# A change to a kernel

A Trainium2 kernel in raw Bass. Each change is traced through the code before it is run; then its result is given, and at the end why.

## The inputs

From the reference program:

~~~python
kernel_name = 'mk_adj_resnorm_d4_adj_512_1c36ef'
~~~

The reference program's inputs, by name, type and shape:

~~~text
x: float32 [128, 128, 512]
adj: float32 [128, 128]
L0_gnn_b: float32 [128]
L1_gnn_W: float32 [512, 512]
L1_gnn_a: float32 [1024, 1]
L1_gnn_beta: float32 [1]
L2_gnn_weight: float32 [512, 512]
L2_gnn_bias: float32 [512]
L3_gnn_Wq: float32 [512, 512]
L3_gnn_bq: float32 [512]
L3_gnn_Wk: float32 [512, 512]
L3_gnn_bk: float32 [512]
L3_gnn_Wv: float32 [512, 512]
L3_gnn_bv: float32 [512]
~~~

## The kernel

This version passes the check below. Parts that the changes do not touch are left out, as marked.

~~~python
from contextlib import ExitStack
import concourse.bass as bass
from concourse import mybir
F32 = mybir.dt.float32
F32R = mybir.dt.float32r
ALU = mybir.AluOpType
ACT = mybir.ActivationFunctionType
AX = mybir.AxisListType
GRAPHS, NODES, FEATS = 128, 128, 512
P = 128
KC = FEATS // P
HEAD = 64
GROUP = 2
BUFS = 2 * GROUP
CHUNKS = KC // GROUP
TILES = 2 * GROUP
EPS = 1e-5
SLOPE = 0.2
SCALE = 1.0 / 8.0
MASKED = -1.0e9 / SCALE
HEAD_ROWS = (slice(0, HEAD), slice(HEAD, P))
L_LOAD = -3
L_EDGE = 0
L_ATT = 1
L_GAT = 2
L_GCN = 3
L_TR = 4
L_V = 5
L_QK = GROUP + 4
L_PV = L_QK + 1
WARM = -(-(L_PV + 2) // BUFS) * BUFS
LOOP_END = WARM + (GRAPHS + L_LOAD - WARM) // BUFS * BUFS
SLOTS = GRAPHS + L_PV
class Slot:
    def __init__(self, base, offset):
        self.base, self.offset = base, offset
    def on(self, lag):
        return not isinstance(self.base, int) or 0 <= self.base + self.offset - lag < GRAPHS
    def first(self, lag):
        return isinstance(self.base, int) and self.base + self.offset == lag
    def graph(self, lag):
        return self.base + (self.offset - lag)
    def buf(self, lag, count):
        return (self.offset - lag) % count
    def part(self, lag):
        return (self.offset - lag) % GROUP
    def wait(self, eng, sem, lag, ago=0):
        value = self.base + (self.offset - lag - ago + 1)
        if not isinstance(self.base, int):
            eng.wait_ge(sem, value)
        elif min(value, GRAPHS) > 0:
            eng.wait_ge(sem, min(value, GRAPHS))
    def wait_last(self, eng, *jobs):
        for sem, lag, ago in jobs:
            if Slot(self.base, self.offset - ago).on(lag):
                Slot(self.base, self.offset - ago).wait(eng, sem, lag)
                return
def slots(eng, emit):
    for s in range(WARM):
        emit(Slot(s - s % BUFS, s % BUFS))
    with eng.Fori(0, (LOOP_END - WARM) // BUFS) as turn:
        for c in range(BUFS):
            emit(Slot(turn * BUFS + WARM, c))
    for s in range(LOOP_END, SLOTS):
        emit(Slot(s - s % BUFS, s % BUFS))
def graph_layers_kernel(nc, x, adj, l0_b, l1_w, l1_a, l1_beta, l2_w, l2_bias,
                        wq, bq, wk, bk, wv, bv, out):
    ctx = ExitStack()
    with ctx:
        def sb(name, shape, dt=F32):
            return ctx.enter_context(nc.sbuf_tensor(name, shape, dt))
        def sem(name):
            return ctx.enter_context(nc.semaphore(name))
# ... lines 74 to 84 left out
        qb_col = sb("qb_col", [P, KC])
        kb_col = sb("kb_col", [P, KC])
        half_neg = sb("half_neg", [P, 1])
        eps_col = sb("eps_col", [P, 1])
        u1 = sb("u1", [P, FEATS])
        u2 = sb("u2", [P, FEATS])
        bias2 = sb("bias2", [P, FEATS])
        bv_row = sb("bv_row", [P, FEATS])
# ... lines 93 to 97 left out
        x3 = sb("x3", [P, 2, FEATS])
        x4 = sb("x4", [P, BUFS, FEATS])
        e1 = sb("e1", [P, FEATS])
        r1 = sb("r1", [P, 2, FEATS])
        r2 = sb("r2", [P, FEATS])
        y1_hi, y1_lo = sb("y1_hi", [P, FEATS], F32R), sb("y1_lo", [P, FEATS], F32R)
        y2_hi, y2_lo = sb("y2_hi", [P, FEATS], F32R), sb("y2_lo", [P, FEATS], F32R)
        xt_hi = sb("xt_hi", [P, KC, BUFS, P], F32R)
        xt_lo = sb("xt_lo", [P, KC, BUFS, P], F32R)
        q_hi, q_lo = (sb(f"q_{n}", [P, CHUNKS, GROUP * P], F32R) for n in ("hi", "lo"))
        k_hi, k_lo = (sb(f"k_{n}", [P, CHUNKS, GROUP, 2, P], F32R) for n in ("hi", "lo"))
        v_sb = sb("v_sb", [P, BUFS, FEATS])
        probs = sb("probs", [P, 2, CHUNKS, TILES, P])
        probs_t = sb("probs_t", [P, CHUNKS, TILES, P])
        o_norm = sb("o_norm", [P, GROUP, CHUNKS * P])
        out_sb = sb("out_sb", [P, GROUP, FEATS])
        z0 = sb("z0", [P, 2, P])
        att_e = sb("att_e", [P, 2, P])
        att_p = sb("att_p", [P, 2, P])
# ... lines 117 to 119 left out
        s1_col = sb("s1_col", [P, 4])
        s2_col = sb("s2_col", [P, 4])
        att_max = sb("att_max", [P, 2])
        att_nmax = sb("att_nmax", [P, 2])
        att_sum = sb("att_sum", [P, 2])
# ... lines 125 to 130 left out
        mv = {n: sb(f"mv_{n}", [P, 2, 2 * k]) for n, k in (("0", 1), ("1", 1), ("2", 1), ("3", GROUP))}
        ve = {n: sb(f"ve_{n}", [P, k]) for n, k in (("0", 1), ("1", 1), ("2", 1), ("3", GROUP))}
        rs = {n: sb(f"rs_{n}", [P, 2, k]) for n, k in (("0", 1), ("1", 1), ("2", 1), ("3", GROUP))}
        sc_max = sb("sc_max", [P, CHUNKS, TILES])
        sc_nmax = sb("sc_nmax", [P, CHUNKS, TILES])
        sc_sum = sb("sc_sum", [P, 2, CHUNKS * TILES])
        sc_inv = sb("sc_inv", [P, CHUNKS * TILES])
        rot = [ctx.enter_context(nc.psum_tensor(f"rot{n}", [P, 512], F32)) for n in range(4)]
        score_bank = [ctx.enter_context(nc.psum_tensor(f"score{n}", [P, 512], F32)) for n in range(2)]
        s2_bank = ctx.enter_context(nc.psum_tensor("s2_bank", [P, 512], F32))
        att_bank = ctx.enter_context(nc.psum_tensor("att_bank", [P, 512], F32))
        def q_bank(c):
            return rot[0][:, c * GROUP * P:(c + 1) * GROUP * P]
        def k_bank(c, rows):
            return rot[2][rows, c * GROUP * P:(c + 1) * GROUP * P].rearrange("p (g n) -> p g n", g=GROUP)
        stage = [probs[:, :, :, :, :].rearrange("p a b t n -> p (a b t n)").rearrange("p (k n) -> p k n", k=KC),
# ... lines 147 to 152 left out
        adj_hi_done, x_hi_done, x_lo_done = sem("adj_hi_done"), sem("x_hi_done"), sem("x_lo_done")
        ident_zero, ident_done, consts_done = sem("ident_zero"), sem("ident_done"), sem("consts_done")
# ... lines 155 to 157 left out
        out_stored = [sem(f"out_stored{n}") for n in range(GROUP)]
        (s2_mm, q_mm, y1_mm, k_mm, pt0_mm, pt1_mm, att_t_mm, z1_mm, y2_mm, pv_mm, edge_mm, score_mm,
         z2_mm, xt_mm, v_mm) = (sem(n) for n in (
            "s2_mm", "q_mm", "y1_mm", "k_mm", "pt0_mm", "pt1_mm", "att_t_mm", "z1_mm", "y2_mm",
            "pv_mm", "edge_mm", "score_mm", "z2_mm", "xt_mm", "v_mm"))
        (z0_done, q_hi_done, y1_hi_done, att_exp, k_hi_done, pt0_done, att_t_done, e1_done,
         y2_hi_done, score_exp, xt_hi_done, v_done) = (sem(n) for n in (
            "z0_done", "q_hi_done", "y1_hi_done", "att_exp", "k_hi_done", "pt0_done", "att_t_done",
            "e1_done", "y2_hi_done", "score_exp", "xt_hi_done", "v_done"))
        (q_lo_done, k_lo_done, lrelu_done, att_max_done, att_nmax_done, y1_lo_done, att_inv_done, att_n_done,
         pt1_done, r1_done, y2_lo_done, o_norm_done, inv_done, edge_max_done, edge_c_done,
         edge_m_done, edge_d_done, masked_done, score_max_done, score_nmax_done, x1_done, dots_done,
         x2_done, r2_done, xt_lo_done, x3_done, out_done) = (sem(n) for n in (
            "q_lo_done", "k_lo_done", "lrelu_done", "att_max_done", "att_nmax_done", "y1_lo_done",
            "att_inv_done", "att_n_done", "pt1_done", "r1_done", "y2_lo_done",
            "o_norm_done", "inv_done", "edge_max_done", "edge_c_done", "edge_m_done", "edge_d_done",
            "masked_done", "score_max_done", "score_nmax_done", "x1_done", "dots_done", "x2_done",
            "r2_done", "xt_lo_done", "x3_done", "out_done"))
        st_done = {n: sem(f"st_done{n}") for n in "0123"}
        mv_done = {n: sem(f"mv_done{n}") for n in "0123"}
        ve_done = {n: sem(f"ve_done{n}") for n in "0123"}
        rs_done = {n: sem(f"rs_done{n}") for n in "0123"}
        (e1m_done, r1_sum_done, x2b_done, x4_init, x4_done) = (sem(n) for n in (
            "e1m_done", "r1_sum_done", "x2b_done", "x4_init", "x4_done"))
        w_order = ["w1", "w2", "wv", "wq", "wk"]
        w_dram = {"w1": l1_w, "w2": l2_w, "wq": wq, "wk": wk, "wv": wv}
        N_CONST = 10
        block = ctx.enter_context(nc.Block())
        @block.sync
        def _(sp):
            def load(graph, buf):
                sp.dma_start(x_in[:, buf, :], x[bass.ds(graph, 1), :, :].rearrange("b i c -> i (b c)"))\
                  .then_inc(x_loaded[buf], 16)
            for dst, src in ((adj_sb[:, :], adj),
                             (b0_col[:, :], l0_b.rearrange("(p o) -> p o", o=1)),
                             (beta_col[:, :], l1_beta.rearrange("(p o) -> p o", o=1).to_broadcast([P, 1])),
                             (a_rows, l1_a.rearrange("(t n) o -> o t n", t=2).to_broadcast([P, 2, FEATS])),
                             (qb_col[:, :], bq.rearrange("(k p) -> p k", p=P)),
                             (kb_col[:, :], bk.rearrange("(k p) -> p k", p=P)),
                             (bias2[:, :], l2_bias.rearrange("(o n) -> o n", o=1).to_broadcast([P, FEATS])),
                             (bv_row[:, :], bv.rearrange("(o n) -> o n", o=1).to_broadcast([P, FEATS]))):
                sp.dma_start(dst, src, allow_slow_non_contiguous=True).then_inc(const_in, 16)
            for n in range(-L_LOAD):
                load(n, n % 4)
                if n < 2:
                    sp.dma_start(stage[n], w_dram[w_order[n]].rearrange("(k p) n -> p k n", p=P))\
                      .then_inc(w_in[n], 16)
            def emit(slot):
                if slot.on(L_LOAD):
                    buf = slot.buf(L_LOAD, 4)
                    slot.wait(sp, x_lo_done, L_LOAD, 4)
                    slot.wait(sp, x1_done, L_LOAD, 4)
                    load(slot.graph(L_LOAD), buf)
                for n in range(2, len(w_order)):
                    if slot.first(n - 1):
                        sp.wait_ge(w_lo_done, n - 1)
                        sp.dma_start(stage[n % 2], w_dram[w_order[n]].rearrange("(k p) n -> p k n", p=P))\
                          .then_inc(w_in[n % 2], 16)
                if slot.on(L_PV) and slot.part(L_PV) == GROUP - 1:
                    slot.wait(sp, out_done, L_PV)
                    for g in range(GROUP):
                        sp.dma_start(out[bass.ds(slot.graph(L_PV + GROUP - 1 - g), 1), :, :].rearrange("b i c -> i (b c)"),
                                     out_sb[:, g, :]).then_inc(out_stored[g], 16)
            slots(sp, emit)
            for g in range(GROUP):
                sp.wait_ge(out_stored[g], 16 * GRAPHS // GROUP)
        @block.gpsimd
        def _(pool):
            pool.memset(ident[:, :], 0.0).then_inc(ident_zero, 1)
            pool.memset(half_neg[:, :], -0.5).then_inc(ident_zero, 1)
            pool.memset(eps_col[:, :], EPS).then_inc(ident_zero, 1)
            pool.wait_ge(ident_zero, 3)
            for k in (k_hi, k_lo):
                pool.memset(k[:, :, :, :, :].bitcast(F32), 0.0).then_inc(k_zero, 1)
            pool.affine_select(out=ident[:, :], in_=ident[:, :], compare_op=ALU.not_equal, fill=1.0,
                               base=0, pattern=[[-1, P]], channel_multiplier=1).then_inc(ident_done, 1)
            def inv_std(slot, n, lag, count=1):
                add_eps(slot, n, lag, count)
                power(slot, n, lag, count)
            def add_eps(slot, n, lag, count=1):
                slot.wait(pool, mv_done[n], lag)
                var = mv[n][:, slot.buf(lag, 2) if count == 1 else 0, :].rearrange("p (g t) -> p g t", t=2)[:, :, 1]
                pool.tensor_tensor(ve[n][:, :], var, eps_col[:, 0:1].to_broadcast([P, count]), ALU.add)\
                    .then_inc(ve_done[n], count)
            def power(slot, n, lag, count=1):
                slot.wait(pool, ve_done[n], lag)
                pool.tensor_tensor(rs[n][:, slot.buf(lag, 2) if count == 1 else 0, :], ve[n][:, :],
                                   half_neg[:, 0:1].to_broadcast([P, count]), ALU.pow)\
                    .then_inc(rs_done[n], count)
            def emit(slot):
                if slot.on(L_V):
                    slot.wait(pool, x3_done, L_V)
                    slot.wait(pool, out_done, L_V, BUFS)
                    pool.tensor_tensor(x4[:, slot.buf(L_V, BUFS), :], x3[:, slot.buf(L_V, 2), :],
                                       bv_row[:, :], ALU.add).then_inc(x4_init, 1)
                if slot.on(L_GCN):
                    slot.wait(pool, x2_done, L_GCN)
                    slot.wait(pool, r2_done, L_GCN, 1)
                    pool.tensor_tensor(x2b[:, :], x2[:, slot.buf(L_GCN, 2), :], bias2[:, :], ALU.add)\
                        .then_inc(x2b_done, 1)
                if slot.on(L_EDGE):
                    slot.wait(pool, x_hi_done, L_EDGE)
                    slot.wait(pool, edge_mm, L_EDGE, 1)
                    pool.tensor_tensor(x_lo[:, :], x_in[:, slot.buf(L_EDGE, 4), :], x_hi[:, :].bitcast(F32),
                                       ALU.subtract).then_inc(x_lo_done, 1)
                if slot.on(L_GAT):
                    slot.wait(pool, e1_done, L_GAT)
                if slot.on(L_EDGE):
                    add_eps(slot, "0", L_EDGE)
                if slot.on(L_GAT):
                    b2 = slot.buf(L_GAT, 2)
                    pool.tensor_scalar(e1[:, :], e1[:, :], 1.0, -1.0, ALU.min, ALU.add)\
                        .then_inc(e1m_done, 1)
                if slot.on(L_EDGE):
                    power(slot, "0", L_EDGE)
                if slot.on(L_GAT):
                    slot.wait(pool, e1m_done, L_GAT)
                    slot.wait(pool, r1_done, L_GAT)
                    pool.tensor_tensor(r1[:, b2, :], r1[:, b2, :], e1[:, :], ALU.add)\
                        .then_inc(r1_sum_done, 1)
                if slot.on(L_PV):
                    k, first = slot.part(L_PV), slot.buf(L_PV, BUFS) // GROUP * GROUP
                    slot.wait(pool, o_norm_done, L_PV)
                    if k == 0:
                        slot.wait(pool, x4_init, L_PV - (GROUP - 1))
                    res = x4[:, first:first + GROUP, k * CHUNKS * P:(k + 1) * CHUNKS * P]
                    pool.tensor_tensor(res, res, o_norm[:, :, :], ALU.add).then_inc(x4_done, 1)
                if slot.on(L_GAT):
                    inv_std(slot, "1", L_GAT)
                if slot.on(L_GCN):
                    inv_std(slot, "2", L_GCN)
                if slot.on(L_PV) and slot.part(L_PV) == GROUP - 1:
                    inv_std(slot, "3", L_PV, GROUP)
            slots(pool, emit)
        @block.scalar
        def _(act):
            def split_weight(n):
                act.wait_ge(w_in[n % 2], 16 * (n // 2 + 1))
                act.activation(weights[w_order[n]][0][:, :, :], stage[n % 2], ACT.Copy).then_inc(w_hi_done, 1)
            act.wait_ge(k_zero, 2)
            act.wait_ge(setup_mm, 1)
            act.activation(adj_t_hi[:, :], att_bank[:, 0:P], ACT.Copy).then_inc(adj_hi_done, 1)
            def biased(dst, src, bias):
                return act.activation(dst, src, ACT.Identity, bias=bias)
            def emit(slot):
                if Slot(slot.base, slot.offset - 1).on(L_V):
# ... lines 304 to 306 left out
                    act.activation(v_sb[:, slot.buf(lag, BUFS), :], rot[3][:, :], ACT.Copy)\
                        .then_inc(v_done, 1)
                if slot.on(L_QK):
                    slot.wait(act, q_mm, L_QK)
                    slot.wait(act, score_mm, L_QK, 1)
                    for c in range(CHUNKS):
                        chunk = slot.part(L_QK) * CHUNKS + c
                        ins = biased(q_hi[:, c, :], q_bank(c), qb_col[:, chunk:chunk + 1])
                    ins.then_inc(q_hi_done, 1)
                if slot.on(L_GAT):
                    slot.wait(act, z1_mm, L_GAT, 1)
                    slot.wait(act, y1_mm, L_GAT)
                    act.activation(y1_hi[:, :], rot[1][:, :], ACT.Copy).then_inc(y1_hi_done, 1)
                if slot.on(L_EDGE):
                    b4 = slot.buf(L_EDGE, 4)
                    act.wait_ge(x_loaded[b4], (slot.graph(L_EDGE) - b4) * 4 + 16)
                    slot.wait(act, edge_mm, L_EDGE, 1)
                    slot.wait(act, x_lo_done, L_EDGE, 1)
                    act.activation(x_hi[:, :], x_in[:, b4, :], ACT.Copy).then_inc(x_hi_done, 1)
                if slot.on(L_ATT):
                    b2, b4 = slot.buf(L_ATT, 2), slot.buf(L_ATT, 4)
                    slot.wait(act, s2_mm, L_ATT)
                    slot.wait(act, lrelu_done, L_ATT, 2)
                    act.activation(z0[:, b2, :], s2_bank[:, 0:P], ACT.Identity,
                                   bias=s1_col[:, b4:b4 + 1]).then_inc(z0_done, 1)
                if slot.on(L_ATT):
                    slot.wait(act, att_nmax_done, L_ATT)
                    slot.wait(act, att_n_done, L_ATT, 2)
                    act.activation(att_p[:, b2, :], att_e[:, b2, :], ACT.Exp, bias=att_nmax[:, b2:b2 + 1],
                                   accum_out=att_sum[:, b2:b2 + 1]).then_inc(att_exp, 1)
                if slot.on(L_QK):
                    slot.wait(act, k_mm, L_QK)
                    for c in range(CHUNKS):
                        chunk = slot.part(L_QK) * CHUNKS + c
                        for h, rows in enumerate(HEAD_ROWS):
                            ins = biased(k_hi[rows, c, :, h, :], k_bank(c, rows), kb_col[rows, chunk:chunk + 1])
                    ins.then_inc(k_hi_done, 1)
                if slot.on(L_PV):
                    slot.wait(act, pt0_mm, L_PV)
                    slot.wait(act, pv_mm, L_PV, 1)
# ... lines 347 to 351 left out
                if slot.on(L_GAT):
                    slot.wait(act, z1_mm, L_GAT)
                    slot.wait(act, r1_sum_done, L_GAT, 1)
                    act.activation(e1[:, :], rot[1][:, :], ACT.Exp).then_inc(e1_done, 1)
                if slot.on(L_GCN):
                    slot.wait(act, z2_mm, L_GCN, 1)
# ... lines 358 to 388 left out
        def _(dve):
# ... lines 390 to 413 left out
            def split_weight(n):
                dve.wait_ge(w_hi_done, n + 1)
                dve.tensor_tensor(weights[w_order[n]][1][:, :, :], stage[n % 2],
                                  weights[w_order[n]][0][:, :, :].bitcast(F32), ALU.subtract)\
                   .then_inc(w_lo_done, 1)
            def biased_low(dst, src, bias, high):
                return dve.scalar_tensor_tensor(out=dst, in0=src, scalar=bias, in1=high.bitcast(F32),
                                                op0=ALU.add, op1=ALU.subtract)
            def statistics(n, src, g=0):
                dve.bn_stats(st[n][:, 6 * g:6 * g + 6], src).then_inc(st_done[n], 1)
            def aggregate(n, par, count=1):
                for g in range(count):
                    dve.bn_aggr(mv[n][:, par, 2 * g:2 * g + 2], st[n][:, 6 * g:6 * g + 6])\
                       .then_inc(mv_done[n], 1)
            def emit(slot):
                if slot.on(L_GAT):
                    slot.wait(dve, y1_hi_done, L_GAT)
                    dve.tensor_tensor(y1_lo[:, :], rot[1][:, :], y1_hi[:, :].bitcast(F32), ALU.subtract)\
                        .then_inc(y1_lo_done, 1)
                if slot.on(L_QK):
                    slot.wait(dve, q_hi_done, L_QK)
                    for c in range(CHUNKS):
                        chunk = slot.part(L_QK) * CHUNKS + c
                        ins = biased_low(q_lo[:, c, :], q_bank(c), qb_col[:, chunk:chunk + 1], q_hi[:, c, :])
                    ins.then_inc(q_lo_done, 1)
                if slot.on(L_ATT):
                    a2 = slot.buf(L_ATT, 2)
                    slot.wait(dve, z0_done, L_ATT)
                    slot.wait(dve, att_exp, L_ATT, 2)
                    dve.scalar_tensor_tensor(out=att_e[:, a2, :], in0=z0[:, a2, :], scalar=SLOPE,
                                             in1=z0[:, a2, :], op0=ALU.mult, op1=ALU.max)\
                        .then_inc(lrelu_done, 1)
                    slot.wait(dve, lrelu_done, L_ATT)
                if slot.on(L_EDGE):
                    b4 = slot.buf(L_EDGE, 4)
                    dve.wait_ge(x_loaded[b4], (slot.graph(L_EDGE) - b4) * 4 + 16)
                    statistics("0", x_in[:, b4, :])
                if slot.on(L_ATT):
# ... lines 452 to 456 left out
                if slot.on(L_ATT):
                    slot.wait(dve, att_max_done, L_ATT)
                    dve.tensor_scalar(att_nmax[:, a2:a2 + 1], att_max[:, a2:a2 + 1], -1.0, None, ALU.mult)\
                        .then_inc(att_nmax_done, 1)
                if slot.on(L_EDGE):
                    aggregate("0", slot.buf(L_EDGE, 2))
                if slot.on(L_ATT):
                    slot.wait(dve, att_exp, L_ATT)
                    dve.reciprocal(att_inv[:, a2:a2 + 1], att_sum[:, a2:a2 + 1]).then_inc(att_inv_done, 1)
                    slot.wait(dve, att_inv_done, L_ATT)
                    slot.wait(dve, att_t_mm, L_ATT, 2)
                    dve.scalar_tensor_tensor(out=att_n[:, a2, :], in0=att_p[:, a2, :],
                                             scalar=att_inv[:, a2:a2 + 1], in1=beta_i[:, :],
                                             op0=ALU.mult, op1=ALU.add).then_inc(att_n_done, 1)
                if slot.on(L_QK):
                    slot.wait(dve, k_hi_done, L_QK)
                    for c in range(CHUNKS):
                        chunk = slot.part(L_QK) * CHUNKS + c
                        for h, rows in enumerate(HEAD_ROWS):
                            ins = biased_low(k_lo[rows, c, :, h, :], k_bank(c, rows),
                                             kb_col[rows, chunk:chunk + 1], k_hi[rows, c, :, h, :])
                    ins.then_inc(k_lo_done, 1)
                if slot.on(L_PV):
                    par = slot.buf(L_PV, 2)
                    slot.wait(dve, score_exp, L_PV)
                    slot.wait(dve, o_norm_done, L_PV, 1)
                    dve.reciprocal(sc_inv[:, :], sc_sum[:, par, :]).then_inc(inv_done, 1)
                if slot.on(L_GAT):
                    g2, g4 = slot.buf(L_GAT, 2), slot.buf(L_GAT, 4)
                    slot.wait(dve, e1_done, L_GAT)
                    slot.wait(dve, x2_done, L_GAT, 2)
                    dve.scalar_tensor_tensor(out=r1[:, g2, :], in0=rot[1][:, :], scalar=0.0,
                                             in1=x1[:, g4, :], op0=ALU.max, op1=ALU.add)\
                        .then_inc(r1_done, 1)
                if slot.on(L_GCN):
                    slot.wait(dve, y2_hi_done, L_GCN)
                    dve.tensor_tensor(y2_lo[:, :], rot[2][:, :], y2_hi[:, :].bitcast(F32), ALU.subtract)\
                        .then_inc(y2_lo_done, 1)
# ... lines 495 to 572 left out
                if slot.on(L_GCN):
                    slot.wait(dve, r2_done, L_GCN)
                    statistics("2", r2[:, :])
                    slot.wait(dve, st_done["2"], L_GCN)
                if slot.on(L_GAT):
                    slot.wait(dve, rs_done["1"], L_GAT)
                    slot.wait(dve, x2b_done, L_GAT, 2)
                    slot.wait(dve, y2_mm, L_GAT, 2)
                    dve.tensor_scalar(x2[:, g2, :], r1[:, g2, :], mv["1"][:, g2, 0:1], rs["1"][:, g2, 0:1],
                                      ALU.subtract, ALU.mult).then_inc(x2_done, 1)
                if slot.on(L_GCN):
                    aggregate("2", slot.buf(L_GCN, 2))
                    c2 = slot.buf(L_GCN, 2)
                    slot.wait(dve, rs_done["2"], L_GCN)
                    slot.wait(dve, xt_mm, L_GCN, 2)
                    slot.wait(dve, x4_init, L_GCN, 2)
                    dve.tensor_scalar(x3[:, c2, :], r2[:, :], mv["2"][:, c2, 0:1], rs["2"][:, c2, 0:1],
                                      ALU.subtract, ALU.mult).then_inc(x3_done, 1)
                if slot.on(L_PV) and slot.part(L_PV) == GROUP - 1:
                    slot.wait(dve, rs_done["3"], L_PV)
                    for g in range(GROUP):
                        stored = (slot.graph(L_PV) - (GROUP - 1)) * (16 // GROUP)
                        if not (isinstance(stored, int) and stored <= 0):
                            dve.wait_ge(out_stored[g], stored)
                        ins = dve.tensor_scalar(out_sb[:, g, :], x4[:, first + g, :],
                                                mv["3"][:, 0, 2 * g:2 * g + 1], rs["3"][:, 0, g:g + 1],
                                                ALU.subtract, ALU.mult)
                        ins.then_inc(out_done, 1)
                for n in range(len(w_order)):
                    if slot.first(n):
                        split_weight(n)
            slots(dve, emit)
        @block.tensor
        def _(pe):
            def three(outp, lhs, rhs, first, last):
                (lh, ll), (rh, rl) = lhs, rhs
                pe.matmul(outp, lh, rh, start=first, stop=False)
                pe.matmul(outp, lh, rl, start=False, stop=False)
                return pe.matmul(outp, ll, rh, start=False, stop=last)
            def dense(bank, lhs, w):
                for k in range(KC):
                    ins = three(bank[:, :], [a[:, k, :] for a in lhs], [b[:, k, :] for b in weights[w]],
                                k == 0, k == KC - 1)
                return ins
# ... lines 617 to 626 left out
            def weight_split(slot, w, lag):
                if slot.first(lag):
                    pe.wait_ge(w_lo_done, w_order.index(w) + 1)
            y1 = [a[:, :].rearrange("p (k n) -> p k n", k=KC) for a in (y1_hi, y1_lo)]
            y2 = [a[:, :].rearrange("p (k n) -> p k n", k=KC) for a in (y2_hi, y2_lo)]
            def projection(bank, w, slot):
                first = slot.buf(L_QK, BUFS) // GROUP * GROUP
                for c in range(CHUNKS):
                    chunk = slot.part(L_QK) * CHUNKS + c
                    for k in range(KC):
                        ins = three(bank[:, c * GROUP * P:(c + 1) * GROUP * P],
                                    [a[:, k, chunk * P:(chunk + 1) * P] for a in weights[w]],
                                    [b[:, k, first:first + GROUP, :].rearrange("p g n -> p (g n)") for b in (xt_hi, xt_lo)],
                                    k == 0, k == KC - 1)
                return ins
            def emit(slot):
# ... lines 643 to 648 left out
                if slot.on(L_ATT):
                    b4 = slot.buf(L_ATT, 4)
                    slot.wait(pe, dots_done, L_ATT)
                    slot.wait(pe, z0_done, L_ATT, 1)
                    pe.transpose(s2_bank[:, 0:P], s2_col[:, b4:b4 + 1].to_broadcast([P, P]), ident[:, :])\
                      .then_inc(s2_mm, 1)
                if slot.on(L_GAT):
                    g2, g4 = slot.buf(L_GAT, 2), slot.buf(L_GAT, 4)
                    slot.wait(pe, att_t_done, L_GAT)
                    slot.wait_last(pe, (r2_done, L_GCN, 1), (r1_done, L_GAT, 1))
                    slot.wait(pe, r1_done, L_GAT, 1)
                    for k in range(KC):
                        ins = pe.matmul(rot[1][:, k * P:(k + 1) * P], x1[:, g4, k * P:(k + 1) * P],
                                        att_t[:, g2, :], start=True, stop=True)
                    ins.then_inc(y1_mm, 1)
                if slot.on(L_QK):
                    slot.wait_last(pe, (xt_lo_done, L_TR, 1), (y2_lo_done, L_GCN, 1), (k_lo_done, L_QK, 1))
                    projection(rot[2], "wk", slot).then_inc(k_mm, 1)
                if slot.on(L_PV):
                    par = slot.buf(L_PV, 2)
                    slot.wait(pe, score_exp, L_PV)
                    slot.wait_last(pe, (v_done, L_V, 1), (o_norm_done, L_PV, 1))
                    for t in range(TILES):
                        ins = pe.transpose(rot[3][:, t * P:(t + 1) * P], probs[:, par, 0, t, :], ident[:, :])
                    ins.then_inc(pt0_mm, 1)
                    slot.wait_last(pe, (q_lo_done, L_QK, 0), (pt1_done, L_PV, 1))
                    for t in range(TILES):
                        ins = pe.transpose(rot[0][:, t * P:(t + 1) * P], probs[:, par, 1, t, :], ident[:, :])
                    ins.then_inc(pt1_mm, 1)
                if slot.on(L_GAT):
                    slot.wait(pe, y1_lo_done, L_GAT)
                    weight_split(slot, "w1", L_GAT)
                    dense(rot[1], y1, "w1").then_inc(z1_mm, 1)
                if slot.on(L_GCN):
                    slot.wait(pe, x2_done, L_GCN)
                    slot.wait_last(pe, (k_lo_done, L_QK, 0), (xt_lo_done, L_TR, 1), (y2_lo_done, L_GCN, 1))
                    for k in range(KC):
                        ins = pe.matmul(rot[2][:, k * P:(k + 1) * P], x2[:, slot.buf(L_GCN, 2), k * P:(k + 1) * P],
                                        adj_t[:, :], start=True, stop=True)
                    ins.then_inc(y2_mm, 1)
                if slot.on(L_PV):
                    slot.wait(pe, pt0_done, L_PV)
                    slot.wait(pe, pt1_done, L_PV)
                    if slot.part(L_PV) == 0:
                        slot.wait(pe, v_done, L_PV - (GROUP - 1))
                    first = slot.buf(L_PV, BUFS) // GROUP * GROUP
                    for g in range(GROUP):
# ... lines 696 to 702 left out
                if slot.on(L_ATT):
                    slot.wait(pe, att_n_done, L_ATT)
                    slot.wait(pe, att_t_done, L_ATT, 1)
                    pe.transpose(att_bank[:, 0:P], att_n[:, slot.buf(L_ATT, 2), :], ident[:, :])\
                      .then_inc(att_t_mm, 1)
                if slot.on(L_EDGE):
                    b4 = slot.buf(L_EDGE, 4)
                    slot.wait(pe, x_lo_done, L_EDGE)
                    slot.wait_last(pe, (pt1_done, L_PV, 0), (q_lo_done, L_QK, 0), (edge_max_done, L_EDGE, 1))
                    three(rot[0][:, :], (adj_t_hi[:, :], adj_t_lo[:, :]), (x_hi[:, :], x_lo[:, :]), True, True)\
                        .then_inc(edge_mm, 1)
                if slot.on(L_TR):
                    slot.wait(pe, x3_done, L_TR)
                    slot.wait_last(pe, (y2_lo_done, L_GCN, 0), (k_lo_done, L_QK, 0), (xt_lo_done, L_TR, 1))
                    for k in range(KC):
                        ins = pe.transpose(rot[2][:, k * P:(k + 1) * P], x3[:, slot.buf(L_TR, 2), k * P:(k + 1) * P],
                                           ident[:, :])
                    ins.then_inc(xt_mm, 1)
                if slot.on(L_QK):
                    slot.wait(pe, q_lo_done, L_QK)
                    slot.wait(pe, k_lo_done, L_QK)
                    slot.wait(pe, score_exp, L_QK, 1)
                    for c in range(CHUNKS):
                        for g in range(GROUP):
# ... lines 727 to 743 left out
_INS = ["x", "adj", "L0_gnn_b", "L1_gnn_W", "L1_gnn_a", "L1_gnn_beta", "L2_gnn_weight", "L2_gnn_bias",
        "L3_gnn_Wq", "L3_gnn_bq", "L3_gnn_Wk", "L3_gnn_bk", "L3_gnn_Wv", "L3_gnn_bv"]
def kernel(**inputs):
# ... lines 747 to 752 left out
    for name in _INS:
        a = _np.ascontiguousarray(inputs[name])
        arrays[f"in_{name}"] = a
        args.append(nc.dram_tensor(f"in_{name}", a.shape, _mybir.dt.from_np(a.dtype), kind="ExternalInput").ap())
    args.append(nc.dram_tensor("out_x", (GRAPHS, NODES, FEATS), _mybir.dt.float32, kind="ExternalOutput").ap())
# ... lines 758 to 761 left out
~~~

## The check

Each version is built for the chip and then run in the instruction-level simulator with its race detector on. The run must end, and the outputs must be finite and agree with the reference within bounds. A version can fail by a data race, a semaphore race, a deadlock, NaN or inf, wrong values, a read of memory that it has not written, or a refusal by the build. The simulator fills memory that was never written with NaN and refuses most reads of bytes that still belong to an earlier tile.

## Change 1, to the kernel above

~~~diff
--- before.py
+++ after.py
@@ -28,9 +28,10 @@
 L_V = 5
 L_QK = GROUP + 4
 L_PV = L_QK + 1
-WARM = -(-(L_PV + 2) // BUFS) * BUFS
+L_OUT = L_PV + 1
+WARM = -(-(L_OUT + 2) // BUFS) * BUFS
 LOOP_END = WARM + (GRAPHS + L_LOAD - WARM) // BUFS * BUFS
-SLOTS = GRAPHS + L_PV
+SLOTS = GRAPHS + L_OUT
 class Slot:
     def __init__(self, base, offset):
         self.base, self.offset = base, offset
@@ -85,6 +86,7 @@
         qb_col = sb("qb_col", [P, KC])
         kb_col = sb("kb_col", [P, KC])
         half_neg = sb("half_neg", [P, 1])
+        neg_one = sb("neg_one", [P, 1])
         eps_col = sb("eps_col", [P, 1])
         u1 = sb("u1", [P, FEATS])
         u2 = sb("u2", [P, FEATS])
@@ -106,11 +108,11 @@
         xt_lo = sb("xt_lo", [P, KC, BUFS, P], F32R)
         q_hi, q_lo = (sb(f"q_{n}", [P, CHUNKS, GROUP * P], F32R) for n in ("hi", "lo"))
         k_hi, k_lo = (sb(f"k_{n}", [P, CHUNKS, GROUP, 2, P], F32R) for n in ("hi", "lo"))
+        k_sb = sb("k_sb", [P, CHUNKS, GROUP, P])
         v_sb = sb("v_sb", [P, BUFS, FEATS])
         probs = sb("probs", [P, 2, CHUNKS, TILES, P])
         probs_t = sb("probs_t", [P, CHUNKS, TILES, P])
         o_norm = sb("o_norm", [P, GROUP, CHUNKS * P])
-        out_sb = sb("out_sb", [P, GROUP, FEATS])
         z0 = sb("z0", [P, 2, P])
         att_e = sb("att_e", [P, 2, P])
         att_p = sb("att_p", [P, 2, P])
@@ -131,6 +133,8 @@
         mv = {n: sb(f"mv_{n}", [P, 2, 2 * k]) for n, k in (("0", 1), ("1", 1), ("2", 1), ("3", GROUP))}
         ve = {n: sb(f"ve_{n}", [P, k]) for n, k in (("0", 1), ("1", 1), ("2", 1), ("3", GROUP))}
         rs = {n: sb(f"rs_{n}", [P, 2, k]) for n, k in (("0", 1), ("1", 1), ("2", 1), ("3", GROUP))}
+        out_shift = sb("out_shift", [P, GROUP])
+        neg_mean = sb("neg_mean", [P, GROUP])
         sc_max = sb("sc_max", [P, CHUNKS, TILES])
         sc_nmax = sb("sc_nmax", [P, CHUNKS, TILES])
         sc_sum = sb("sc_sum", [P, 2, CHUNKS * TILES])
@@ -161,24 +165,25 @@
             "s2_mm", "q_mm", "y1_mm", "k_mm", "pt0_mm", "pt1_mm", "att_t_mm", "z1_mm", "y2_mm",
             "pv_mm", "edge_mm", "score_mm", "z2_mm", "xt_mm", "v_mm"))
         (z0_done, q_hi_done, y1_hi_done, att_exp, k_hi_done, pt0_done, att_t_done, e1_done,
-         y2_hi_done, score_exp, xt_hi_done, v_done) = (sem(n) for n in (
+         y2_hi_done, score_exp, xt_hi_done, v_done, out_done) = (sem(n) for n in (
             "z0_done", "q_hi_done", "y1_hi_done", "att_exp", "k_hi_done", "pt0_done", "att_t_done",
-            "e1_done", "y2_hi_done", "score_exp", "xt_hi_done", "v_done"))
-        (q_lo_done, k_lo_done, lrelu_done, att_max_done, att_nmax_done, y1_lo_done, att_inv_done, att_n_done,
+            "e1_done", "y2_hi_done", "score_exp", "xt_hi_done", "v_done", "out_done"))
+        (q_lo_done, lrelu_done, att_max_done, att_nmax_done, y1_lo_done, att_inv_done, att_n_done,
          pt1_done, r1_done, y2_lo_done, o_norm_done, inv_done, edge_max_done, edge_c_done,
          edge_m_done, edge_d_done, masked_done, score_max_done, score_nmax_done, x1_done, dots_done,
-         x2_done, r2_done, xt_lo_done, x3_done, out_done) = (sem(n) for n in (
-            "q_lo_done", "k_lo_done", "lrelu_done", "att_max_done", "att_nmax_done", "y1_lo_done",
+         x2_done, r2_done, xt_lo_done, x3_done) = (sem(n) for n in (
+            "q_lo_done", "lrelu_done", "att_max_done", "att_nmax_done", "y1_lo_done",
             "att_inv_done", "att_n_done", "pt1_done", "r1_done", "y2_lo_done",
             "o_norm_done", "inv_done", "edge_max_done", "edge_c_done", "edge_m_done", "edge_d_done",
             "masked_done", "score_max_done", "score_nmax_done", "x1_done", "dots_done", "x2_done",
-            "r2_done", "xt_lo_done", "x3_done", "out_done"))
+            "r2_done", "xt_lo_done", "x3_done"))
         st_done = {n: sem(f"st_done{n}") for n in "0123"}
         mv_done = {n: sem(f"mv_done{n}") for n in "0123"}
         ve_done = {n: sem(f"ve_done{n}") for n in "0123"}
         rs_done = {n: sem(f"rs_done{n}") for n in "0123"}
         (e1m_done, r1_sum_done, x2b_done, x4_init, x4_done) = (sem(n) for n in (
             "e1m_done", "r1_sum_done", "x2b_done", "x4_init", "x4_done"))
+        k_lo_done, neg_mean_done, out_shift_done = sem("k_lo_done"), sem("neg_mean_done"), sem("out_shift_done")
         w_order = ["w1", "w2", "wv", "wq", "wk"]
         w_dram = {"w1": l1_w, "w2": l2_w, "wq": wq, "wk": wk, "wv": wv}
         N_CONST = 10
@@ -213,11 +218,12 @@
                         sp.wait_ge(w_lo_done, n - 1)
                         sp.dma_start(stage[n % 2], w_dram[w_order[n]].rearrange("(k p) n -> p k n", p=P))\
                           .then_inc(w_in[n % 2], 16)
-                if slot.on(L_PV) and slot.part(L_PV) == GROUP - 1:
-                    slot.wait(sp, out_done, L_PV)
+                if slot.on(L_OUT) and slot.part(L_OUT) == GROUP - 1:
+                    slot.wait(sp, out_done, L_OUT)
+                    first = slot.buf(L_OUT, BUFS) // GROUP * GROUP
                     for g in range(GROUP):
-                        sp.dma_start(out[bass.ds(slot.graph(L_PV + GROUP - 1 - g), 1), :, :].rearrange("b i c -> i (b c)"),
-                                     out_sb[:, g, :]).then_inc(out_stored[g], 16)
+                        sp.dma_start(out[bass.ds(slot.graph(L_OUT + GROUP - 1 - g), 1), :, :].rearrange("b i c -> i (b c)"),
+                                     x4[:, first + g, :]).then_inc(out_stored[g], 16)
             slots(sp, emit)
             for g in range(GROUP):
                 sp.wait_ge(out_stored[g], 16 * GRAPHS // GROUP)
@@ -226,7 +232,8 @@
             pool.memset(ident[:, :], 0.0).then_inc(ident_zero, 1)
             pool.memset(half_neg[:, :], -0.5).then_inc(ident_zero, 1)
             pool.memset(eps_col[:, :], EPS).then_inc(ident_zero, 1)
-            pool.wait_ge(ident_zero, 3)
+            pool.memset(neg_one[:, :], -1.0).then_inc(ident_zero, 1)
+            pool.wait_ge(ident_zero, 4)
             for k in (k_hi, k_lo):
                 pool.memset(k[:, :, :, :, :].bitcast(F32), 0.0).then_inc(k_zero, 1)
             pool.affine_select(out=ident[:, :], in_=ident[:, :], compare_op=ALU.not_equal, fill=1.0,
@@ -245,11 +252,6 @@
                                    half_neg[:, 0:1].to_broadcast([P, count]), ALU.pow)\
                     .then_inc(rs_done[n], count)
             def emit(slot):
-                if slot.on(L_V):
-                    slot.wait(pool, x3_done, L_V)
-                    slot.wait(pool, out_done, L_V, BUFS)
-                    pool.tensor_tensor(x4[:, slot.buf(L_V, BUFS), :], x3[:, slot.buf(L_V, 2), :],
-                                       bv_row[:, :], ALU.add).then_inc(x4_init, 1)
                 if slot.on(L_GCN):
                     slot.wait(pool, x2_done, L_GCN)
                     slot.wait(pool, r2_done, L_GCN, 1)
@@ -260,6 +262,14 @@
                     slot.wait(pool, edge_mm, L_EDGE, 1)
                     pool.tensor_tensor(x_lo[:, :], x_in[:, slot.buf(L_EDGE, 4), :], x_hi[:, :].bitcast(F32),
                                        ALU.subtract).then_inc(x_lo_done, 1)
+                if slot.on(L_QK):
+                    slot.wait(pool, k_hi_done, L_QK)
+                    slot.wait(pool, score_mm, L_QK, 1)
+                    for c in range(CHUNKS):
+                        for h, rows in enumerate(HEAD_ROWS):
+                            ins = pool.tensor_tensor(k_lo[rows, c, :, h, :], k_sb[rows, c, :, :],
+                                                     k_hi[rows, c, :, h, :].bitcast(F32), ALU.subtract)
+                    ins.then_inc(k_lo_done, 1)
                 if slot.on(L_GAT):
                     slot.wait(pool, e1_done, L_GAT)
                 if slot.on(L_EDGE):
@@ -282,12 +292,28 @@
                         slot.wait(pool, x4_init, L_PV - (GROUP - 1))
                     res = x4[:, first:first + GROUP, k * CHUNKS * P:(k + 1) * CHUNKS * P]
                     pool.tensor_tensor(res, res, o_norm[:, :, :], ALU.add).then_inc(x4_done, 1)
+                if slot.on(L_V):
+                    slot.wait(pool, x3_done, L_V)
+                    stored = (slot.graph(L_V) - slot.part(L_V) - BUFS) * (16 // GROUP) + 16
+                    if not (isinstance(stored, int) and stored <= 0):
+                        pool.wait_ge(out_stored[slot.part(L_V)], stored)
+                    pool.tensor_tensor(x4[:, slot.buf(L_V, BUFS), :], x3[:, slot.buf(L_V, 2), :],
+                                       bv_row[:, :], ALU.add).then_inc(x4_init, 1)
                 if slot.on(L_GAT):
                     inv_std(slot, "1", L_GAT)
                 if slot.on(L_GCN):
                     inv_std(slot, "2", L_GCN)
                 if slot.on(L_PV) and slot.part(L_PV) == GROUP - 1:
                     inv_std(slot, "3", L_PV, GROUP)
+                    mean = mv["3"][:, 0, :].rearrange("p (g t) -> p g t", t=2)[:, :, 0]
+                    slot.wait(pool, mv_done["3"], L_PV)
+                    pool.tensor_tensor(neg_mean[:, :], mean, neg_one[:, 0:1].to_broadcast([P, GROUP]),
+                                       ALU.mult).then_inc(neg_mean_done, GROUP)
+                    slot.wait(pool, neg_mean_done, L_PV)
+                    slot.wait(pool, rs_done["3"], L_PV)
+                    slot.wait(pool, out_done, L_PV, GROUP)
+                    pool.tensor_tensor(out_shift[:, :], neg_mean[:, :], rs["3"][:, 0, :], ALU.mult)\
+                        .then_inc(out_shift_done, GROUP)
             slots(pool, emit)
         @block.scalar
         def _(act):
@@ -317,30 +343,40 @@
                     slot.wait(act, z1_mm, L_GAT, 1)
                     slot.wait(act, y1_mm, L_GAT)
                     act.activation(y1_hi[:, :], rot[1][:, :], ACT.Copy).then_inc(y1_hi_done, 1)
+                if slot.on(L_ATT):
+                    b2, b4 = slot.buf(L_ATT, 2), slot.buf(L_ATT, 4)
+                    slot.wait(act, s2_mm, L_ATT)
+                    slot.wait(act, lrelu_done, L_ATT, 2)
+                    act.activation(z0[:, b2, :], s2_bank[:, 0:P], ACT.Identity,
+                                   bias=s1_col[:, b4:b4 + 1]).then_inc(z0_done, 1)
+                if slot.on(L_OUT) and slot.part(L_OUT) == GROUP - 1:
+                    slot.wait(act, out_shift_done, L_OUT)
+                    first = slot.buf(L_OUT, BUFS) // GROUP * GROUP
+                    for g in range(GROUP):
+                        act.activation(x4[:, first + g, :], x4[:, first + g, :], ACT.Identity,
+                                       bias=out_shift[:, g:g + 1], scale=rs["3"][:, 0, g:g + 1])\
+                           .then_inc(out_done, 1)
                 if slot.on(L_EDGE):
                     b4 = slot.buf(L_EDGE, 4)
                     act.wait_ge(x_loaded[b4], (slot.graph(L_EDGE) - b4) * 4 + 16)
                     slot.wait(act, edge_mm, L_EDGE, 1)
                     slot.wait(act, x_lo_done, L_EDGE, 1)
                     act.activation(x_hi[:, :], x_in[:, b4, :], ACT.Copy).then_inc(x_hi_done, 1)
-                if slot.on(L_ATT):
-                    b2, b4 = slot.buf(L_ATT, 2), slot.buf(L_ATT, 4)
-                    slot.wait(act, s2_mm, L_ATT)
-                    slot.wait(act, lrelu_done, L_ATT, 2)
-                    act.activation(z0[:, b2, :], s2_bank[:, 0:P], ACT.Identity,
-                                   bias=s1_col[:, b4:b4 + 1]).then_inc(z0_done, 1)
+                if slot.on(L_QK):
+                    slot.wait(act, k_mm, L_QK)
+                    slot.wait(act, k_lo_done, L_QK, 1)
+                    for c in range(CHUNKS):
+                        chunk = slot.part(L_QK) * CHUNKS + c
+                        for h, rows in enumerate(HEAD_ROWS):
+                            ins = biased(k_hi[rows, c, :, h, :], k_bank(c, rows), kb_col[rows, chunk:chunk + 1])
+                        ins = act.activation(k_sb[:, c, :, :], k_bank(c, slice(0, P)), ACT.Identity,
+                                             bias=kb_col[:, chunk:chunk + 1])
+                    ins.then_inc(k_hi_done, 1)
                 if slot.on(L_ATT):
                     slot.wait(act, att_nmax_done, L_ATT)
                     slot.wait(act, att_n_done, L_ATT, 2)
                     act.activation(att_p[:, b2, :], att_e[:, b2, :], ACT.Exp, bias=att_nmax[:, b2:b2 + 1],
                                    accum_out=att_sum[:, b2:b2 + 1]).then_inc(att_exp, 1)
-                if slot.on(L_QK):
-                    slot.wait(act, k_mm, L_QK)
-                    for c in range(CHUNKS):
-                        chunk = slot.part(L_QK) * CHUNKS + c
-                        for h, rows in enumerate(HEAD_ROWS):
-                            ins = biased(k_hi[rows, c, :, h, :], k_bank(c, rows), kb_col[rows, chunk:chunk + 1])
-                    ins.then_inc(k_hi_done, 1)
                 if slot.on(L_PV):
                     slot.wait(act, pt0_mm, L_PV)
                     slot.wait(act, pv_mm, L_PV, 1)
@@ -426,16 +462,23 @@
                     dve.bn_aggr(mv[n][:, par, 2 * g:2 * g + 2], st[n][:, 6 * g:6 * g + 6])\
                        .then_inc(mv_done[n], 1)
             def emit(slot):
-                if slot.on(L_GAT):
-                    slot.wait(dve, y1_hi_done, L_GAT)
-                    dve.tensor_tensor(y1_lo[:, :], rot[1][:, :], y1_hi[:, :].bitcast(F32), ALU.subtract)\
-                        .then_inc(y1_lo_done, 1)
                 if slot.on(L_QK):
                     slot.wait(dve, q_hi_done, L_QK)
                     for c in range(CHUNKS):
                         chunk = slot.part(L_QK) * CHUNKS + c
                         ins = biased_low(q_lo[:, c, :], q_bank(c), qb_col[:, chunk:chunk + 1], q_hi[:, c, :])
                     ins.then_inc(q_lo_done, 1)
+                if slot.on(L_GAT):
+                    slot.wait(dve, y1_hi_done, L_GAT)
+                    dve.tensor_tensor(y1_lo[:, :], rot[1][:, :], y1_hi[:, :].bitcast(F32), ALU.subtract)\
+                        .then_inc(y1_lo_done, 1)
+                if slot.on(L_TR):
+                    c2 = slot.buf(L_TR, 2)
+                    slot.wait(dve, rs_done["2"], L_TR)
+                    slot.wait(dve, xt_mm, L_TR, 2)
+                    slot.wait(dve, x4_init, L_TR, 2)
+                    dve.tensor_scalar(x3[:, c2, :], r2[:, :], mv["2"][:, c2, 0:1], rs["2"][:, c2, 0:1],
+                                      ALU.subtract, ALU.mult).then_inc(x3_done, 1)
                 if slot.on(L_ATT):
                     a2 = slot.buf(L_ATT, 2)
                     slot.wait(dve, z0_done, L_ATT)
@@ -468,14 +511,6 @@
                     dve.scalar_tensor_tensor(out=att_n[:, a2, :], in0=att_p[:, a2, :],
                                              scalar=att_inv[:, a2:a2 + 1], in1=beta_i[:, :],
                                              op0=ALU.mult, op1=ALU.add).then_inc(att_n_done, 1)
-                if slot.on(L_QK):
-                    slot.wait(dve, k_hi_done, L_QK)
-                    for c in range(CHUNKS):
-                        chunk = slot.part(L_QK) * CHUNKS + c
-                        for h, rows in enumerate(HEAD_ROWS):
-                            ins = biased_low(k_lo[rows, c, :, h, :], k_bank(c, rows),
-                                             kb_col[rows, chunk:chunk + 1], k_hi[rows, c, :, h, :])
-                    ins.then_inc(k_lo_done, 1)
                 if slot.on(L_PV):
                     par = slot.buf(L_PV, 2)
                     slot.wait(dve, score_exp, L_PV)
@@ -582,22 +617,6 @@
                                       ALU.subtract, ALU.mult).then_inc(x2_done, 1)
                 if slot.on(L_GCN):
                     aggregate("2", slot.buf(L_GCN, 2))
-                    c2 = slot.buf(L_GCN, 2)
-                    slot.wait(dve, rs_done["2"], L_GCN)
-                    slot.wait(dve, xt_mm, L_GCN, 2)
-                    slot.wait(dve, x4_init, L_GCN, 2)
-                    dve.tensor_scalar(x3[:, c2, :], r2[:, :], mv["2"][:, c2, 0:1], rs["2"][:, c2, 0:1],
-                                      ALU.subtract, ALU.mult).then_inc(x3_done, 1)
-                if slot.on(L_PV) and slot.part(L_PV) == GROUP - 1:
-                    slot.wait(dve, rs_done["3"], L_PV)
-                    for g in range(GROUP):
-                        stored = (slot.graph(L_PV) - (GROUP - 1)) * (16 // GROUP)
-                        if not (isinstance(stored, int) and stored <= 0):
-                            dve.wait_ge(out_stored[g], stored)
-                        ins = dve.tensor_scalar(out_sb[:, g, :], x4[:, first + g, :],
-                                                mv["3"][:, 0, 2 * g:2 * g + 1], rs["3"][:, 0, g:g + 1],
-                                                ALU.subtract, ALU.mult)
-                        ins.then_inc(out_done, 1)
                 for n in range(len(w_order)):
                     if slot.first(n):
                         split_weight(n)
@@ -662,7 +681,7 @@
                                         att_t[:, g2, :], start=True, stop=True)
                     ins.then_inc(y1_mm, 1)
                 if slot.on(L_QK):
-                    slot.wait_last(pe, (xt_lo_done, L_TR, 1), (y2_lo_done, L_GCN, 1), (k_lo_done, L_QK, 1))
+                    slot.wait_last(pe, (xt_lo_done, L_TR, 1), (y2_lo_done, L_GCN, 1), (k_hi_done, L_QK, 1))
                     projection(rot[2], "wk", slot).then_inc(k_mm, 1)
                 if slot.on(L_PV):
                     par = slot.buf(L_PV, 2)
@@ -681,7 +700,7 @@
                     dense(rot[1], y1, "w1").then_inc(z1_mm, 1)
                 if slot.on(L_GCN):
                     slot.wait(pe, x2_done, L_GCN)
-                    slot.wait_last(pe, (k_lo_done, L_QK, 0), (xt_lo_done, L_TR, 1), (y2_lo_done, L_GCN, 1))
+                    slot.wait_last(pe, (k_hi_done, L_QK, 0), (xt_lo_done, L_TR, 1), (y2_lo_done, L_GCN, 1))
                     for k in range(KC):
                         ins = pe.matmul(rot[2][:, k * P:(k + 1) * P], x2[:, slot.buf(L_GCN, 2), k * P:(k + 1) * P],
                                         adj_t[:, :], start=True, stop=True)
@@ -713,7 +732,7 @@
                         .then_inc(edge_mm, 1)
                 if slot.on(L_TR):
                     slot.wait(pe, x3_done, L_TR)
-                    slot.wait_last(pe, (y2_lo_done, L_GCN, 0), (k_lo_done, L_QK, 0), (xt_lo_done, L_TR, 1))
+                    slot.wait_last(pe, (y2_lo_done, L_GCN, 0), (k_hi_done, L_QK, 0), (xt_lo_done, L_TR, 1))
                     for k in range(KC):
                         ins = pe.transpose(rot[2][:, k * P:(k + 1) * P], x3[:, slot.buf(L_TR, 2), k * P:(k + 1) * P],
                                            ident[:, :])
~~~

### Trace

1. The hunks, in order.
- Constants: `L_OUT` = 8, `WARM` = 12, `LOOP_END` = 12 + 113 // 4 * 4 = 124, `SLOTS` = 136.
- New SBUF tensors `neg_one`, `k_sb`, `out_shift`, `neg_mean`; `out_sb` removed.
- Semaphores regrouped; `neg_mean_done` and `out_shift_done` added.
- Sync: the store moves to `L_OUT` and reads `x4`.
- GpSimd: `neg_one` memset, `ident_zero` wait 4; the `x4` init moves down and waits on `out_stored`; `k_lo` made from `k_sb` and `k_hi`; `neg_mean` and `out_shift` added.
- Scalar: `z0` moves up; in-place normalisation of `x4` at `L_OUT`; the k block moves up, also writes `k_sb`, waits `k_lo_done`.
- Vector: q before y1; `x3` moves from the end of `L_GCN` to the top of `L_TR`; `k_lo` and output blocks removed.
- Tensor: three `wait_last` lists take `k_hi_done` in place of `k_lo_done`.

2. Wait arithmetic. In slot s, `slot.wait(eng, sem, lag, ago)` waits for s − lag − ago + 1. Lags: GAT 2, GCN 3, TR 4, V 5, QK 6, PV 7, OUT 8. The loop covers slots 12 to 123, where every lag names a graph below 128 (the load reaches 126). Slot 135 finishes graph 127.

3. Are the new operands legal? GpSimd has no PSUM access, and its `k_lo` operation reads `k_sb` and `k_hi`, both SBUF, on the same `rows`. `k_sb[:, c, :, :]` is [128, 2, 128], matching `k_bank(c, slice(0, P))`. SBUF loses 4096 B per partition for `out_sb` and gains 2048 B for `k_sb` plus three small columns, so the total shrinks. `ident_zero` has four increments and a wait of 4.

4. The k path. Scalar in slot s waits `k_mm` ≥ s−5 and `k_lo_done` ≥ s−6, so the previous GpSimd read of `k_sb` and `k_hi` is complete. GpSimd waits `k_hi_done` ≥ s−5 and `score_mm` ≥ s−6 before overwriting `k_lo`. The Scalar overwrite of `k_hi` is covered by `slot.wait(act, score_mm, L_QK, 1)` in the q block earlier in the slot. Scalar is now the only reader of the k values in `rot[2]`, so `k_hi_done` is the right release for the Tensor engine. The four GpSimd writes are disjoint, and the increment rides on the last.

5. The store and the `x4` init. Pair (g, g+1), g even, is normalised in slot g+9, where `slot.part(L_OUT)` = 1. For g = 0: slot 9, `first` = 0, `out_done` reaches 2, Sync waits 2 and stores graph 0 from `x4[:, 0]` and graph 1 from `x4[:, 1]`. The init of graph G waits `stored` = (G − part − 4)·8 + 16. G = 4: 16 on `out_stored[0]`, the store of graph 0. G = 5: 16 on `out_stored[1]`. G = 127: 122·8 + 16 = 992, the 62nd store, graph 123, same buffer 3. G = 2 gives 0 and is skipped. The counts hold.

6. Does that wait close a cycle? Init of graph 4 lies in GpSimd slot 9 and needs the Scalar normalisation of slot 9, which needs `out_shift_done` ≥ 2 from GpSimd slot 8. In Scalar slot 9 the normalisation comes before `x_hi`, the k block and `e1`, on which GpSimd slot 9 waits. Vector slot 10 waits `x4_init` ≥ 5, met in GpSimd slot 9. The left-out `k == 0` path waits `x4_init` for graph g+1 in slot g+7, produced in slot g+6. No cycle shows in the printed lines.

7. `x3` on Vector. In slot s the block treats graph s−4, waits `rs_done["2"]` ≥ s−3 (GpSimd slot s−1) and reads the single `r2`. The Vector write of `r2` for graph s−3 is in the left-out lines 495 to 572, later in slot s; its waits are not printed. The Tensor `L_TR` block waits `x3_done` ≥ s−3, now produced at the top of the same slot, with `xt_mm` ≥ s−5 from slot s−2. `mv["2"]` and `rs["2"]` have two parities, and `c2` matches the parity written. Nothing printed breaks here.

8. `neg_mean` and `out_shift`. In slot g+8 GpSimd waits `mv_done["3"]` ≥ g+2, writes `neg_mean`, waits `neg_mean_done` and `rs_done["3"]` ≥ g+2, then `slot.wait(pool, out_done, L_PV, GROUP)`, value g, before writing `out_shift`. That protects `out_shift` against the Scalar reads of the previous pair. The formula x·rs + (−mean·rs) equals the old one.

9. `rs["3"]` has a new reader. Scalar reads `scale=rs["3"][:, 0, g:g + 1]` in slot g+9. With `count` = 2, `power` always writes `rs[n][:, 0, :]`, one buffer. Is the next write ordered after that read? The next write is in `inv_std(slot, "3", L_PV, GROUP)` in slot g+10, and it stands before the `out_done` wait of step 8. Its own waits are `mv_done["3"]` and `ve_done["3"]`. Before the change the reader was Vector, ahead of the next `aggregate`; that link went with the removed block. An indirect path is needed.

10. Indirect paths for pair (0, 1): reads in Scalar slot 9, rewrite in GpSimd slot 10. GpSimd slot 9 waits `out_stored[0]` ≥ 16, which follows Sync's `out_done` ≥ 2, which counts both normalising activations. GpSimd slot 10 also waits `out_stored[1]` ≥ 16 in the `L_V` block, directly above `inv_std`. In general pair g is covered by the init of graphs g+4 and g+5. This corrects the suspicion of step 9 while `L_V` is on.

11. The tail. `L_V` is on up to slot 132 (graph 127), covering pair (122, 123). Pair (124, 125) is normalised in Scalar slot 133, and GpSimd rewrites `rs["3"]` in slot 134. `slot.on(L_V)` is false in slots 133 and 134, so the `out_stored` wait is gone. `L_QK` is on in slot 133 (graph 127): GpSimd waits `k_hi_done` ≥ 128, incremented by the last activation of the Scalar k block, which follows the normalisation in slot 133. The Trainium skill, "PSUM — Partial Sum Buffer", states that the Scalar queue is strict FIFO and that an engine-attached increment fires on completion. The passing of `k_hi_done` ≥ 128 therefore follows the two reads of `rs["3"]`, and GpSimd slot 134 comes after that wait. The tail closes on `slot.wait(pool, k_hi_done, L_QK)`.

12. `mv["3"]` has a new GpSimd reader in slot g+8. The next `aggregate` on Vector in slot g+10 is left out, with its waits. It works on the statistics of `x4`, taken after the GpSimd add that raises `x4_done` in slot g+10, later on GpSimd than the `neg_mean_done` wait of slot g+8. The in-place Scalar write of `x4` follows the statistics reads through `st_done`, `mv_done["3"]` and `out_shift_done`.

13. Weighing. Counts, operands and the store path agree. The riskiest printed access is the rewrite of `rs["3"]` ahead of the `out_done` wait, closed by `pool.wait_ge(out_stored[slot.part(L_V)], stored)` in steady state and by the `k_hi_done` wait in slot 133. The `r2` overwrite after the moved `x3` read rests on unprinted waits and stays the open risk. The forecast is a pass.

Verdict before the run: it passes the check (chance of passing: 57 in 100).

### Result

The version failed with a data race.

~~~text
RaceCondition: Serialization hazard (Pool instruction with Q7 core 4 reading SBUF partitions 64-79 then Pool instruction with Q7 core 0 reading SBUF partitions 64-79): the earlier instruction is Pool instruction #58 and engine Pool is only synchronized with Pool instructions through #55 when the current instruction issues; two Q7 cores both reading, or both writing, the same 16 SBUF partitions at the same time can corrupt data and hang the Pool engine (seen on trn2 hardware). Make the Pool engine wait for the earlier instruction's completion before it issues the current one.
Earlier instruction:
I-333 :  PL TensorTensor wait:S[edge_mm]>=6 out=[dt.float32r@x_lo_set:[[512, 128], [1, 512]]] in=[dt.float32@x_in_set+1024:[[2048, 128], [1, 512]], dt.float32@x_hi_set:[[512, 128], [1, 512]]] op=AluOpType.subtract  update:S[x_lo_done]++1
Current instruction:
I-336 :  PL TensorTensor out=[dt.float32r@k_lo_set+65664:[[1024, 64], [256, 2], [1, 128]]] in=[dt.float32@k_sb_set+32768:[[512, 64], [1, 256]], dt.float32@k_hi_set+65664:[[1024, 64], [256, 2], [1, 128]]] op=AluOpType.subtract 
~~~

## Trying a fix

Both lines of the message are Pool reads. I-333 is the `x_lo` subtract on 128 partitions from partition 0, so core 4 serves 64-79. I-336 starts at partition 64: 65664 = 64·1024 + 128 in `k_lo` and 32768 = 64·512 in `k_sb`, hence c = 0, h = 1. Cores count from the operand's start, so core 0 serves 64-79. In slot 6 Pool issues `x_lo`, then both halves, and nothing before the second half waits for `x_lo_done`. The change's half-partition `pool.tensor_tensor` sets this off, and the full-height `ve` add behind the block meets the same clash reversed. A repair needs waits or explicit drains on both sides, including slots 128 to 133 where `L_EDGE` is off, or one core mapping throughout. Giving `k_sb` the zero-padded layout of `k_hi` allows full-height subtracts, with 0 − 0 in the unused halves. Every other printed Pool operation is already full height.

~~~diff
--- before.py
+++ after.py
@@ -109,5 +109,5 @@
         q_hi, q_lo = (sb(f"q_{n}", [P, CHUNKS, GROUP * P], F32R) for n in ("hi", "lo"))
         k_hi, k_lo = (sb(f"k_{n}", [P, CHUNKS, GROUP, 2, P], F32R) for n in ("hi", "lo"))
-        k_sb = sb("k_sb", [P, CHUNKS, GROUP, P])
+        k_sb = sb("k_sb", [P, CHUNKS, GROUP, 2, P])
         v_sb = sb("v_sb", [P, BUFS, FEATS])
         probs = sb("probs", [P, 2, CHUNKS, TILES, P])
@@ -234,5 +234,6 @@
             pool.memset(eps_col[:, :], EPS).then_inc(ident_zero, 1)
             pool.memset(neg_one[:, :], -1.0).then_inc(ident_zero, 1)
-            pool.wait_ge(ident_zero, 4)
+            pool.memset(k_sb[:, :, :, :, :], 0.0).then_inc(ident_zero, 1)
+            pool.wait_ge(ident_zero, 5)
             for k in (k_hi, k_lo):
                 pool.memset(k[:, :, :, :, :].bitcast(F32), 0.0).then_inc(k_zero, 1)
@@ -267,7 +268,6 @@
                     slot.wait(pool, score_mm, L_QK, 1)
                     for c in range(CHUNKS):
-                        for h, rows in enumerate(HEAD_ROWS):
-                            ins = pool.tensor_tensor(k_lo[rows, c, :, h, :], k_sb[rows, c, :, :],
-                                                     k_hi[rows, c, :, h, :].bitcast(F32), ALU.subtract)
+                        ins = pool.tensor_tensor(k_lo[:, c, :, :, :], k_sb[:, c, :, :, :],
+                                                 k_hi[:, c, :, :, :].bitcast(F32), ALU.subtract)
                     ins.then_inc(k_lo_done, 1)
                 if slot.on(L_GAT):
@@ -369,7 +369,6 @@
                         chunk = slot.part(L_QK) * CHUNKS + c
                         for h, rows in enumerate(HEAD_ROWS):
-                            ins = biased(k_hi[rows, c, :, h, :], k_bank(c, rows), kb_col[rows, chunk:chunk + 1])
-                        ins = act.activation(k_sb[:, c, :, :], k_bank(c, slice(0, P)), ACT.Identity,
-                                             bias=kb_col[:, chunk:chunk + 1])
+                            biased(k_hi[rows, c, :, h, :], k_bank(c, rows), kb_col[rows, chunk:chunk + 1])
+                            ins = biased(k_sb[rows, c, :, h, :], k_bank(c, rows), kb_col[rows, chunk:chunk + 1])
                     ins.then_inc(k_hi_done, 1)
                 if slot.on(L_ATT):
~~~

All printed Pool operations now start at partition 0, so each core keeps its own 16 partitions and this hazard cannot arise. The memset of `k_sb` finishes before the `k_zero` increments for which Scalar waits, and the existing waits still order the subtracts. `k_sb` grows from 2048 to 4096 bytes per partition, equal to the removed `out_sb`, leaving only small columns as extra. The main risk is a second fault of the change, hidden so far, in or beside left-out lines. Chance of passing: 80 in 100.

The patched version passed the check.

The run confirms that this pairing of Q7 cores was the fault and that no second one lay behind it in the simulator; the patched version was not run on a chip. The patch cures the fault without a new wait. It gives up the 2048 bytes per partition by which `k_sb` had been smaller than the removed `out_sb`, and the single full-height Scalar activation per chunk, and GpSimd also subtracts the zero halves. Waits on `x_lo_done` before, and `k_lo_done` after, could mend slots with `L_EDGE` on.

## Why change 1 failed

The rule comes from the message: two Q7 cores must not both read, or both write, the same 16 partitions unsynchronised, whatever the tensors. The Trainium skill, "GPSIMD Engine Reference", warns that consecutive Pool instructions are no barrier between cores. The message reports corruption and hangs on trn2.

Before the change every printed GpSimd operation started at partition 0 and spanned 128, so each core kept its own 16 partitions and needed no such wait.

The trace in hindsight. Step 4 went wrong by omission. The facts of step 3 hold, among them "both SBUF, on the same `rows`", but they settle only whether the operands are legal. Step 4 closed on "The four GpSimd writes are disjoint, and the increment rides on the last." That sentence is true of the bytes, but the step assumed that GpSimd neighbours on different tensors need no wait. Step 13 was therefore wrong to call the rewrite of `rs["3"]` the riskiest printed access, and its forecast of a pass was wrong.

The printed code showed the novelty. `HEAD_ROWS` holds `slice(HEAD, P)`, so this is the first printed GpSimd operation that starts at partition 64.

Step 6 calls the `k == 0` path "left-out", but it is printed in the GpSimd block. Its numbers hold. The patched version leaves the `r2` read that step 13 held open as the change made it, and it passes.

To carry over. When a change brings together GpSimd instructions whose operands start at different partitions, work out which core serves each group of 16 partitions. Where two cores would both read, or both write, the same group, check that GpSimd waits for the earlier instruction's completion before it issues the later one, even when the tensors differ.
